# A change to a kernel

A Trainium2 kernel in raw Bass. Each change is traced through the code before it is run; then its result is given, and at the end why.

## The inputs

From the reference program:

~~~python
kernel_name = 'mk_prb_d1_jaxref_r8_866db7'
~~~

The reference program's inputs, by name, type and shape:

~~~text
L0_attn_x: float32 [8, 512, 128]
L0_attn_w_qkv: float32 [128, 3072]
L0_attn_w_out: float32 [1024, 128]
L0_attn_b_out: float32 [128]
L0_attn_logit_scale: float32 [16, 1, 1]
L0_ffn_Wqkv: float32 [6, 128, 3072]
L0_ffn_q_scale: float32 [6, 64]
L0_ffn_k_scale: float32 [6, 64]
L0_ffn_Wo: float32 [6, 1024, 128]
L0_ffn_ln_g: float32 [6, 128]
L0_ffn_ln_b: float32 [6, 128]
L0_ffn_W1: float32 [6, 128, 682]
L0_ffn_b1: float32 [6, 682]
L0_ffn_W2: float32 [6, 341, 128]
L0_ffn_b2: float32 [6, 128]
~~~

## The kernel

This version passes the check below. Parts that the changes do not touch are left out, as marked.

~~~python
from contextlib import ExitStack
import numpy as np
import concourse.bass as bass
from concourse import mybir
P = 128
ALU = mybir.AluOpType
ACT = mybir.ActivationFunctionType
F32 = mybir.dt.float32
I32 = mybir.dt.int32
BF16 = mybir.dt.bfloat16
X = mybir.AxisListType.X
DIM = 128
H, DH = 16, 64
PAIRS = H // 2
INNER = H * DH
WIN = 32
KEYS = 2 * WIN
CST = 3 * 128 + KEYS
SEQ = 512
NU = SEQ // P
NW = P // WIN
QK_SCALE = 8.0
MAX_LOG_SCALE = float(np.log(1.0 / 0.01))
NORM_FLOOR = 1e-24
EPS = 1e-5
FH = int(DIM * 4 * 2 / 3)
CH = [P, P, FH - 2 * P]
NC = len(CH)
ONES_ROW = 96
NEG = -1e30
RS = 11
RS_POOL = 12
STEPS = PAIRS * NU
NB_ = 8
FOLD = {(0, 3): 0, (1, 0): 1, (1, 2): 2, (1, 3): 3}
class Turn:
    def __init__(self, l, b, c, v, first=False, last=False):
        self.l, self.b, self.c, self.v, self.first, self.last = l, b, c, v, first, last
        self.static = isinstance(b, int)
# ... lines 40 to 55 left out
    def turn_of(self, b, c):
        return self.static and self.b == b and self.c == c
    def batch(self, d):
        return (self.b + d) % NB_ if self.static else self.b + d
def build(nc, x_in, consts, a_logit, a_bout, a_wqk, a_wv, a_wo, l_wqk, l_wv, l_wo, l_scale, l_w1, l_w2, l_small, out, xd, accd):
    NB = x_in.shape[0]
    L = l_w1.shape[0]
    NBLK = NB * NU
    assert NB == NB_ and L % 2 == 0
    x_dram = x_in.rearrange("b (k p) d -> p (b k) d", p=P)
    out_dram = out.rearrange("b (k p) d -> b p k d", p=P)
    with ExitStack() as ctx:
        def sb(name, shape, dt=F32):
            return ctx.enter_context(nc.sbuf_tensor(name, shape, dt))
        credits = {}
        def sem(name, credit=0):
            s = ctx.enter_context(nc.semaphore(name))
            credits[name] = (s, credit)
            return s
        def at(name, n):
            return n + credits[name][1]
        x = sb("x", [P, NBLK * DIM])
        acc = sb("acc", [P, NBLK * DIM])
        xnT = sb("xnT", [P, SEQ])
        xs = sb("xs", [P, NU, DIM])
        xT = sb("xT", [P, 2, DIM])
        zero = sb("zero", [WIN, DIM])
        xw = sb("xw", [P, NU, NW, DIM])
# ... lines 84 to 87 left out
        qT = sb("qT", [P, PAIRS, P])
        kpad = sb("kpad", [P, H, WIN + SEQ])
        es = sb("es", [P, INNER])
        pn = sb("pn", [P, INNER])
        pT = sb("pT", [P, PAIRS, P])
        y = sb("y", [P, H, P])
        wm = sb("wm", [P, 4 * INNER])
        wv = sb("wv", [P, PAIRS, DIM])
        wo = sb("wo", [P, PAIRS, DIM])
        cst = sb("cst", [P, CST])
        tab = sb("tab", [P, 2, NU, 2, DH])
        tabl = sb("tabl", [P, 2, NU, 2, DH])
        qks = sb("qks", [P, 2, DH])
# ... lines 101 to 105 left out
        rt = sb("rt", [P, 2 * H])
        mx = sb("mx", [P, H])
        den = sb("den", [P, H])
        rden = sb("rden", [P, H])
        sc = sb("sc", [P, H])
# ... lines 111 to 120 stand in the diff
        srn = sb("srn", [P, 2, NU, 2])
        amx = sb("amx", [P, NU, 2])
        anm = sb("anm", [P, NU, 2])
        aden = sb("aden", [P, NU, 2])
        ardn = sb("ardn", [P, NU, 2])
        fhalf = sb("fhalf", [P, NU])
        frn = sb("frn", [P, NU])
        frt = sb("frt", [P, NU])
        xsh = sb("xsh", [P, NU, DIM])
        w1 = sb("w1", [P, 2 * FH])
        w1s = sb("w1s", [P, 2 * FH])
        w2 = sb("w2", [P, NC, DIM])
        sm = sb("sm", [P, 2 + 2 * NC])
        b1s = sb("b1s", [P, 2 * NC])
        fh = sb("fh", [P, NC, SEQ])
        ident = cst[:, 0:P]
        t1 = t12[:, 0:2 * INNER]
        t2 = t12[:, 2 * INNER:4 * INNER]
# ... lines 139 to 144 stand in the diff
        qTA, kTA = (qk[:].rearrange("p (i v c) -> p i v c", i=2, v=2)[:, i] for i in range(2))
        sqA = sq[:, 0:INNER]
        vA = y[:].rearrange("p (v k) d -> p v k d", v=4)
        oTA = es[:].rearrange("p (v c) -> p v c", v=2)
        xnn = pn[:, 0:SEQ]
        fnt = xnT[:]
        fg = qk[:, 0:SEQ]
        fxn = qk[:, 3 * SEQ:4 * SEQ]
        ps = ctx.enter_context(nc.psum_tensor("ps", [P, 8 * 512], F32))
        def bank(n, w=1):
            return ps[:, 512 * n:512 * (n + w)]
        pool0, pool1, pool2, pool3 = bank(0, 2), bank(2, 2), bank(4, 2), bank(6, 2)
        ps_x = bank(1)
# ... lines 158 to 163 stand in the diff
        s_w1 = sem("s_w1")
        s_w2 = sem("s_w2")
        s_xd = sem("s_xd")
        s_accd = sem("s_accd")
        s_accr = sem("s_accr")
        s_wqs = sem("s_wqs")
        s_avg = sem("s_avg")
        s_mask = sem("s_mask")
        s_row = sem("s_row")
        s_zero = sem("s_zero")
        s_sc = sem("s_sc")
        s_m = sem("s_m")
        s_msb = sem("s_msb")
        s_tab = sem("s_tab")
        s_rs = sem("s_rs")
        l_fl = sem("l_fl")
        l_gs = sem("l_gs")
# ... lines 181 to 187 stand in the diff
        a_xtsb = sem("a_xtsb")
        a_p = sem("a_p")
        a_qk = sem("a_qk")
        a_sq = sem("a_sq")
        a_ss = sem("a_ss")
# ... lines 193 to 197 left out
        a_dev = sem("a_dev")
# ... lines 199 to 207 left out
        a_e = sem("a_e")
# ... lines 209 to 221 left out
        l_xt = sem("l_xt")
# ... lines 223 to 254 left out
        f_zero = sem("f_zero")
# ... lines 256 to 272 left out
        def keys(odd, u):
            rows = slice(odd * DH, (odd + 1) * DH)
            return (kpad[rows].rearrange("p (a s) c -> p a s c", s=2)[:, :, odd, WIN + u * P:WIN + (u + 1) * P],
                    pool2[rows].rearrange("p (h c) -> p h c", h=PAIRS))
        def layers(eng, turn):
            def layer(l, v, first=False, last=False):
                for b in range(-1 if first else 0, 2):
                    for c in range(NU):
                        turn(Turn(l, b, c, v, first, last))
                with eng.Fori(2, NB - 1) as b:
                    for c in range(NU):
                        turn(Turn(l, b, c, v, first, last))
                for b in range(NB - 1, NB + 2 if last else NB):
                    for c in range(NU):
                        turn(Turn(l, b, c, v, first, last))
            layer(0, 0, first=True)
            with eng.Fori(0, L // 2 - 1) as pair:
                layer(pair * 2 + 1, 1)
                layer(pair * 2 + 2, 0)
            layer(L - 1, 1, last=True)
        def periods(b, first, last):
            for a in range(-2 if first else 0, PAIRS + 3 if last else PAIRS):
                yield a, b * PAIRS + a, lambda d, a=a: (not first or a + d >= 0) and (not last or a + d < PAIRS)
        def all_batches(eng, attend):
            attend(0, True, False)
            with eng.Fori(1, NB - 1) as b:
                attend(b, False, False)
            attend(NB - 1, False, True)
        def past(eng, s, n):
# ... lines 302 to 309 stand in the diff
        def slot(h):
            return h % 2 * PAIRS + h // 2
        def heads(ap, n):
            return ap.rearrange("p (h d) -> p h d", h=n)
        def newton(pool, done, count, root, half, tmp, steps=range(RS_POOL)):
            const = c15[:, 0:root.shape[-1]]
            for step in steps:
                to, a, b, op = ((tmp, root, root, ALU.mult), (tmp, tmp, half, ALU.mult),
                                (tmp, const, tmp, ALU.subtract), (root, root, tmp, ALU.mult))[step % 4]
# ... lines 319 to 351 stand in the diff
                sp.dma_start(wqkL[v], layer_row(l_wqk, l)).then_inc(s_wq, 16)
            def layer_value_output(l):
                sp.dma_start(wv[:].rearrange("p h d -> p (h d)"), layer_row(l_wv, l)).then_inc(s_wvo, 16)
                sp.dma_start(wo[:].rearrange("p h d -> p (h d)"), layer_row(l_wo, l)).then_inc(s_wvo, 16)
            def layer_scales(l):
                sp.dma_start(qks[:].rearrange("p a d -> p (a d)"),
                             l_scale[bass.ds(l, 1)].rearrange("a n -> (a n)").partition_broadcast(P)).then_inc(s_wqs, 16)
# ... lines 359 to 361 left out
            def layer_down(l):
                sp.dma_start(w2[:].rearrange("p c d -> p (c d)"), layer_row(l_w2, l)).then_inc(s_w2, 16)
            def store_tokens(b):
                rows = x[:, bass.ds(b * SEQ, SEQ)].rearrange("p (k d) -> p k d", k=NU)
                to = xd[bass.ds(b, 1)].rearrange("a n d -> (a n) d")
# ... lines 367 to 375 stand in the diff
            sp.wait_ge(s_zero, 1)
            for b in range(NB):
                sp.dma_start(xd[b, 0:WIN], zero[:]).then_inc(s_xd, 16)
                sp.dma_start(xd[b, WIN:WIN + 1, DH:DIM], zero[0:1, DH:DIM]).then_inc(s_xd, 16)
            def store_sums(b):
                sp.wait_ge(a_acc, (b + 1) * PAIRS)
                sp.dma_start(accd[:, b * SEQ:(b + 1) * SEQ], acc[:, b * SEQ:(b + 1) * SEQ]).then_inc(s_accd, 16)
            for b in range(NB):
                if b >= 2:
                    store_sums(b - 2)
                sp.wait_ge(a_xcp, at("a_xcp", b + 1))
                store_tokens(b)
            sp.wait_ge(a_p, 2 * NB * PAIRS)
            layer_projection(0, 0)
            store_sums(NB - 2)
            sp.wait_ge(s_xd, 64 * NB)
# ... lines 392 to 401 stand in the diff
                        sp.wait_ge(l_xt, NU)
                    rows = xd[bass.ds(s.batch(1), 1)].rearrange("a n d -> (a n) d")
                    sp.dma_start(xs[:, c], rows[WIN + c * P:WIN + (c + 1) * P]).then_inc(l_xs[c], 16)
                if c == 2 and s.ffn(2) and not s.finishes():
                    sp.wait_ge(s_xd, 32 * (2 * NB + s.f2 + 1))
                if s.has(3):
                    u = (c + 3) % NU
                    rows = xd[bass.ds(s.batch(c > 0), 1)].rearrange("a n d -> (a n) d")
                    for twice in range(2):
                        for old in range(2):
                            lo = twice * KEYS + (1 - old) * WIN
                            key0 = u * P + (1 - old) * WIN
                            sp.dma_start(xw[lo:lo + WIN, u],
                                         rows[key0:key0 + P].rearrange("(w k) d -> k w d", w=NW)).then_inc(l_xw[u], 16)
                if s.turn_of(0, 0) and not s.last:
                    sp.wait_ge(s_m, (s.l + 1) * NU)
# ... lines 418 to 423 stand in the diff
                if s.turn_of(1, 2) and not s.first:
                    sp.wait_ge(f_o, s.l * NB)
                    layer_down(s.l)
                if s.turn_of(1, 2) and s.last:
                    sp.wait_ge(l_o, s.l * NBLK)
                    sp.dma_start(wm[:], accd[:]).then_inc(s_accr, 16)
                if s.turn_of(NB - 1, 0) and not s.last:
                    sp.wait_ge(f_bs, s.l + 1)
                    layer_up(s.l + 1)
                if c == 1 and s.ffn(2):
                    if s.finishes():
                        b = s.batch(-2)
                        sp.wait_ge(s_fin, b + 1)
                        sp.dma_start(out_dram[bass.ds(b, 1)].rearrange("b p k d -> p (b k) d"),
                                     x[:, bass.ds(b * SEQ, SEQ)].rearrange("p (k d) -> p k d", k=NU)).then_inc(s_out, 16)
# ... lines 439 to 441 left out
                if c == 3 and s.has(0):
                    b = s.batch(0)
                    rows = x[:, bass.ds(b * SEQ, SEQ)].rearrange("p (k d) -> p k d", k=NU)
                    sp.wait_ge(l_x, t + 1)
                    sp.dma_start(xsh[:, :, 0:DH], rows[:, :, 0:DH]).then_inc(f_ld, 16)
                    sp.dma_start(xsh[1:P, :, DH:DIM], rows[0:P - 1, :, DH:DIM]).then_inc(f_ld, 16)
                    sp.dma_start(xsh[0:1, 1:NU, DH:DIM], rows[P - 1:P, 0:NU - 1, DH:DIM]).then_inc(f_ld, 16)
            layers(sp, turn)
            sp.wait_ge(s_out, 16 * NB)
        @block.gpsimd
        def _(pool):
            nc.gpsimd.memset(zero[:], 0.0).then_inc(s_zero, 1)
            nc.gpsimd.memset(c15[:], 1.5).then_inc(s_avg, 1)
            pool.wait_ge(s_avg, 1)
            def copy_batch(b):
                pool.wait_ge(a_xn, b + 1)
                nc.gpsimd.tensor_copy(x[:, bass.ds(b * SEQ, SEQ)], xnn).then_inc(a_xcp, 1)
            def attend(b, first, last):
                for a, i, has in periods(b, first, last):
                    for j in range(NU):
# ... lines 462 to 466 left out
                        if has(0 if j else -1):
                            t, v = i * NU + j - 1, (j - 1) % NU
                            pool.wait_ge(a_rd, t + 1)
                            nc.gpsimd.tensor_tensor(eA[:, v], eA[:, v], ardn[:, v].unsqueeze(2).to_broadcast([P, 2, SEQ]),
                                                    ALU.mult).then_inc(a_pn, 1)
                        if a == 5 and j == 0 and not last:
# ... lines 473 to 475 left out
            pool.wait_ge(a_acc, NB * PAIRS)
            nc.gpsimd.memset(kpad[:], 0.0).then_inc(s_zero, 1)
            def turn(s):
                c, t = s.c, s.t
                if s.has(1):
                    pool.wait_ge(l_rd, t + 2)
                    past(pool, l_pt, t + 1)
                    nc.gpsimd.tensor_tensor(heads(pn[:], H), heads(es[:], H),
                                            rden[:].unsqueeze(2).to_broadcast([P, H, KEYS]), ALU.mult).then_inc(l_p, 1)
                if s.has(3):
                    pool.wait_ge(l_rq, t + 4)
                    nc.gpsimd.tensor_tensor(t1[:, 0:INNER], t1[:, 0:INNER], t2[:, 0:INNER], ALU.add).then_inc(l_rotq, 1)
                    pool.wait_ge(l_rk, t + 4)
                    nc.gpsimd.tensor_tensor(t1[:, INNER:2 * INNER], t1[:, INNER:2 * INNER], t2[:, INNER:2 * INNER],
                                            ALU.add).then_inc(l_rotk, 1)
                    pool.wait_ge(l_gs, t + 4)
                    newton(pool, l_rs, t + 3, rn[:], ss[:], rt[:])
                if c == 0 and s.ffn(1):
                    n = s.f1
                    pool.wait_ge(f_gs, n + 1)
                    newton(pool, f_rs, n, frn[:], fhalf[:], frt[:])
                    past(pool, f_xt, n)
                    nc.gpsimd.tensor_tensor(heads(fnt, NU), xsh[:], agg[:, :, 0:1].to_broadcast([P, NU, DIM]),
                                            ALU.subtract).then_inc(f_dv, 1)
                    pool.wait_ge(f_dv, n + 1)
                    pool.wait_ge(f_rs, (n + 1) * RS_POOL)
                    nc.gpsimd.tensor_tensor(heads(fnt, NU), heads(fnt, NU), frn[:].unsqueeze(2).to_broadcast([P, NU, DIM]),
                                            ALU.mult).then_inc(f_xn, 1)
# ... lines 504 to 510 stand in the diff
            act.wait_ge(s_sc, 1)
            act.activation(sc[:], sc[:], ACT.Exp).then_inc(s_sc, 1)
            act.wait_ge(s_sc, 2)
            def copy_tokens(b):
                act.wait_ge(a_xt, b + 1)
                act.activation(xnT[:], ps_a, ACT.Copy).then_inc(a_xtsb, 1)
            def attend(b, first, last):
                for a, i, has in periods(b, first, last):
                    for j in range(NU):
                        if a == 6 and j == 0 and not last:
                            copy_tokens(b + 1)
                        if j == 1 and has(1):
                            act.wait_ge(a_tq, i + 2)
                            act.activation(qTA[:, (a + 1) % 2], ps_a, ACT.Copy).then_inc(a_qT, 1)
                        if j == 1 and has(2):
# ... lines 526 to 528 left out
                            act.activation(qkA[:, a % 2, 0:2].rearrange("p u c -> p (u c)"), ps_b, ACT.Copy).then_inc(a_qk, 1)
                        if j == 3 and has(2):
# ... lines 531 to 533 left out
                            act.activation(vA[:, (a + 2) % 4].rearrange("p k d -> p (k d)"), ps_b, ACT.Copy).then_inc(a_vsb, 1)
                        if has(-1 if j < 2 else 0):
                            n, v = i * NU + j - 2, (j - 2) % NU
                            p = n // NU if isinstance(n, int) else i - (j < 2)
# ... lines 538 to 540 left out
                            act.activation(pTA[:, (a - (j < 2)) % 2, 0, :, v * P:(v + 1) * P],
                                           ps_pt.rearrange("p (k q) -> p k q", k=NU), ACT.Copy).then_inc(a_pT0, 1)
                        if j == 1 and has(2):
# ... lines 544 to 546 left out
                            act.activation(sqA[:, 0:SEQ], qkA[:, a % 2, 0:2].rearrange("p u c -> p (u c)"),
                                           ACT.Square).then_inc(a_sq, 1)
                        if j == 2 and has(2):
                            n = i + 2
                            act.wait_ge(a_p, n * 2 + 2)
                            act.activation(qkA[:, a % 2, 2:4].rearrange("p u c -> p (u c)"), ps_a, ACT.Copy).then_inc(a_qk, 1)
                            act.wait_ge(a_qk, n * 2 + 2)
                            act.activation(sqA[:, SEQ:2 * SEQ], qkA[:, a % 2, 2:4].rearrange("p u c -> p (u c)"),
                                           ACT.Square).then_inc(a_sq, 1)
                        if has(0):
                            t = i * NU + j
                            act.wait_ge(a_nm, t + 1)
                            past(act, a_pt1, t - 3)
                            for h in range(2):
# ... lines 561 to 566 stand in the diff
                return act.activation(y[:].rearrange("p (a s) (w q) -> p s w a q", s=2, w=NW)[:, odd],
                                      src.rearrange("p (w a q) -> p w a q", w=NW, a=PAIRS), ACT.Copy)
            def gelu(n, c, layer):
                if c == 0:
                    act.wait_ge(f_bs, layer)
                act.wait_ge(f_u, n * NC + (c + 1))
                past(act, f_h, n * NC + c)
                act.activation(fg[0:CH[c], :], bank(7)[0:CH[c], :], ACT.Gelu,
                               bias=b1s[0:CH[c], NC + c:NC + c + 1]).then_inc(f_g, 1)
            def turn(s):
# ... lines 577 to 581 left out
                if s.has(2):
                    act.wait_ge(l_tq, t + 3)
                    past(act, l_s, t + 2)
                    act.activation(qT[:].rearrange("p h c -> p (h c)"), pool0, ACT.Copy).then_inc(l_qT, 1)
                    act.wait_ge(l_tk, t + 3)
                    act.activation(*keys(0, (c + 2) % NU), ACT.Copy)
                    act.activation(*keys(1, (c + 2) % NU), ACT.Copy).then_inc(l_kT, 1)
                part = fold_part(s)
                if part is not None:
                    n, v, q = part
                    act.wait_ge(s_m, n * NU + q + 1)
                    act.activation(mhL[v][:, q * 4:(q + 1) * 4].rearrange("p h d -> p (h d)"), ps_x, ACT.Copy).then_inc(s_msb, 1)
                if c == 0 and s.ffn(2):
                    gelu(s.f2, 2, None)
                if c == 1 and s.ffn(1):
                    act.wait_ge(f_xt, s.f1 + 1)
                    act.activation(fxn, bank(6), ACT.Copy).then_inc(f_T, 1)
                if c >= 2 and s.ffn(1):
                    gelu(s.f1, c - 2, s.l + (0 if s.first_batch() else 1))
                if s.has(1):
                    act.wait_ge(l_pt, t + 2)
                    past(act, l_y, t + 1)
                    act.activation(pT[:].rearrange("p h c -> p (h c)"), pool2, ACT.Copy).then_inc(l_pT, 1)
                if s.has(4):
                    act.wait_ge(l_xt, t + 5)
                    past(act, l_pk, t + 3)
                    act.activation(xT[:, c % 2], ps_x[:, 0:P], ACT.Copy).then_inc(l_xT, 1)
# ... lines 609 to 616 left out
                if s.has(4):
                    act.wait_ge(l_pq, t + 5)
                    past(act, l_ss, t + 4)
                    act.activation(sq[:, 0:INNER], pool3, ACT.Square).then_inc(l_sqq, 1)
            act.wait_ge(s_zero, 2)
# ... lines 622 to 659 stand in the diff
            def attend(b, first, last):
                for a, i, has in periods(b, first, last):
                    for j in range(NU):
                        if j == 0 and has(-3):
                            n = i - 3
                            tokens = acc[:, bass.ds((b - (a < 3)) * SEQ, SEQ)]
                            dve.wait_ge(a_o, n + 1)
                            if (a - 3) % PAIRS == 0:
# ... lines 668 to 670 left out
                            nc.vector.tensor_tensor(tokens, tokens, ps_b, ALU.add).then_inc(a_acc, 1)
# ... lines 672 to 676 left out
                        if has(0 if j else -1):
                            t, v = i * NU + j - 1, (j - 1) % NU
                            dve.wait_ge(a_e, t + 1)
                            nc.vector.reciprocal(ardn[:, v], aden[:, v]).then_inc(a_rd, 1)
                        if has(0):
                            t = i * NU + j
                            dve.wait_ge(a_s, t + 1)
                            nc.vector.tensor_reduce(amx[:, j], bank(j % 2 * 2, 2).rearrange("p (s k) -> p s k", s=2), X,
# ... lines 685 to 688 left out
                            nc.vector.scalar_tensor_tensor(out=anm[:, j], in0=amx[:, j], scalar=-1.0, in1=srn[:, a % 2, j],
                                                           op0=ALU.mult, op1=ALU.mult).then_inc(a_nm, 1)
# ... lines 691 to 701 left out
                        if j == 2 and has(1):
                            n, v = i + 1, (a + 1) % 2
                            c = (a + 1) % PAIRS
                            root = arn[:].rearrange("p (u c) -> p u c", u=NU)
                            dve.wait_ge(a_rs, (n + 1) * RS_POOL)
                            nc.vector.tensor_tensor(srn[:, v], root[:, :, 0:2], sc[:, 2 * c:2 * c + 2].unsqueeze(1)
                                                    .to_broadcast([P, NU, 2]), ALU.mult).then_inc(a_sr, 1)
                            keysA = qkA[:, v, :, P:2 * P].rearrange("p u (h d) -> p u h d", h=2)
                            nc.vector.tensor_tensor(keysA, keysA, root[:, :, 2:4].unsqueeze(3).to_broadcast([P, NU, 2, DH]),
                                                    ALU.mult).then_inc(a_kn, 1)
                        if j == 3 and has(2):
                            n = i + 2
                            dve.wait_ge(a_sq, 2 * n + 2)
                            nc.vector.tensor_reduce(ass[:], heads(sqA, NU * 4), X, ALU.add).then_inc(a_ss, 1)
                            dve.wait_ge(a_ss, n + 1)
                            nc.vector.tensor_scalar(ass[:], ass[:], NORM_FLOOR, 0.5, ALU.max, ALU.mult).then_inc(a_fl, 1)
# ... lines 718 to 726 stand in the diff
                nc.vector.tensor_tensor(tabl[:, 0].rearrange("p b c d -> p b (c d)"), tab[:, 0].rearrange("p b c d -> p b (c d)"),
                                        qks[:].rearrange("p c d -> p (c d)").unsqueeze(1).to_broadcast([P, NU, 2 * DH]),
                                        ALU.mult)
                for lo, hi in ((0, DH // 2), (DH // 2, 0)):
                    t = nc.vector.tensor_tensor(tabl[:, 1, :, :, lo:lo + DH // 2], tab[:, 1, :, :, lo:lo + DH // 2],
                                                qks[:, :, hi:hi + DH // 2].unsqueeze(1).to_broadcast([P, NU, 2, DH // 2]),
                                                ALU.mult)
                t.then_inc(s_tab, 1)
                dve.wait_ge(s_tab, l + 1)
            def rotate(i, u, src, done):
                half = slice(i * INNER, (i + 1) * INNER)
                q3, t13, t23 = heads(src, H), heads(t1[:, half], H), heads(t2[:, half], H)
                nc.vector.tensor_tensor(t13, q3, tabl[:, 0, u, i].unsqueeze(1).to_broadcast([P, H, DH]), ALU.mult)
                for lo, hi in ((0, DH // 2), (DH // 2, 0)):
                    sine = nc.vector.tensor_tensor(
                        t23[:, :, lo:lo + DH // 2], q3[:, :, hi:hi + DH // 2],
                        tabl[:, 1, u, i, lo:lo + DH // 2].unsqueeze(1).to_broadcast([P, H, DH // 2]), ALU.mult)
                sine.then_inc(done, 1)
            def statistics(n):
                dve.wait_ge(f_ld, (n + 1) * 48)
                for k in range(NU):
# ... lines 748 to 754 stand in the diff
                dve.wait_ge(f_mv, n + 1)
                nc.vector.tensor_scalar(fhalf[:], agg[:, :, 1], EPS, 0.5, ALU.add, ALU.mult).then_inc(f_hv, 1)
                dve.wait_ge(f_hv, n + 1)
                nc.vector.tensor_scalar(frn[:].bitcast(I32), fhalf[:].bitcast(I32), -0.5, float(0x5F3759DF - (1 << 22)),
                                        ALU.mult, ALU.add).then_inc(f_gs, 1)
            def gate(n, c):
                dve.wait_ge(f_g, n * NC + (c + 1))
                if c == 0:
                    past(dve, f_o, n)
                nc.vector.scalar_tensor_tensor(out=fh[0:CH[c], c], in0=bank(6)[0:CH[c], :], scalar=b1s[0:CH[c], c:c + 1],
                                               in1=fg[0:CH[c], :], op0=ALU.add, op1=ALU.mult).then_inc(f_h, 1)
            def ffn_bias(l):
                dve.wait_ge(s_w1, (l + 1) * 32)
                past(dve, f_u, l * NB * NC)
                nc.vector.tensor_scalar(w1s[:], w1[:], sm[:, 0:1], None, ALU.mult).then_inc(f_w, 1)
                dve.wait_ge(f_b, l + 1)
                for half in range(2):
                    c0 = half * NC
                    nc.vector.tensor_tensor(b1s[:, c0:c0 + NC - 1], sm[:, 2 + c0:1 + c0 + NC], ps_x[:, c0:c0 + NC - 1], ALU.add)
                    last = nc.vector.tensor_tensor(b1s[0:CH[-1], c0 + NC - 1:c0 + NC], sm[0:CH[-1], 1 + c0 + NC:2 + c0 + NC],
                                                   ps_x[0:CH[-1], c0 + NC - 1:c0 + NC], ALU.add)
                last.then_inc(f_bs, 1)
                dve.wait_ge(f_bs, l + 1)
            def turn(s):
                c, t = s.c, s.t
                if s.has(1):
                    dve.wait_ge(l_e, t + 2)
                    nc.vector.tensor_reduce(den[:], heads(es[:], H), X, ALU.add).then_inc(l_den, 1)
                    dve.wait_ge(l_den, t + 2)
                    nc.vector.reciprocal(rden[:], den[:]).then_inc(l_rd, 1)
                if s.turn_of(NB - 1, 1) and not s.last:
                    scale_tables(s.l + 1)
                if s.has(3):
# ... lines 788 to 793 left out
                    nc.vector.tensor_reduce(ss[:], heads(sq[:], 2 * H), X, ALU.add).then_inc(l_ss, 1)
                    dve.wait_ge(l_ss, t + 4)
                    nc.vector.tensor_scalar(ss[:], ss[:], NORM_FLOOR, 0.5, ALU.max, ALU.mult).then_inc(l_fl, 1)
                    dve.wait_ge(l_fl, t + 4)
                    nc.vector.tensor_scalar(rn[:].bitcast(I32), ss[:].bitcast(I32), -0.5, float(0x5F3759DF - (1 << 22)),
                                            ALU.mult, ALU.add).then_inc(l_gs, 1)
                if c == 0 and s.ffn(1):
                    statistics(s.f1)
                if s.has(0):
                    dve.wait_ge(l_o, t + 1)
                    xb = x[:, bass.ds((s.b * NU + c) * DIM, DIM)]
                    nc.vector.tensor_tensor(xb, xb, ps_o, ALU.add).then_inc(l_x, 1)
                if c == 0 and s.ffn(2):
                    gate(s.f2, 2)
                if c == 1 and s.ffn(2):
                    n = s.f2
                    dve.wait_ge(f_o, n + 1)
                    xb = x[:, bass.ds(s.batch(-2) * SEQ, SEQ)]
                    nc.vector.tensor_tensor(xb, xb, bank(7), ALU.add).then_inc(f_x, 1)
                    if s.finishes():
                        dve.wait_ge(f_x, n + 1)
                        dve.wait_ge(s_accr, 16)
                        nc.vector.tensor_tensor(xb, xb, wm[:, bass.ds(s.batch(-2) * SEQ, SEQ)], ALU.add).then_inc(s_fin, 1)
                if s.turn_of(1, 1):
# ... lines 818 to 820 left out
                if s.has(2):
                    dve.wait_ge(l_s, t + 3)
                    nc.vector.tensor_reduce(mx[:], heads(pool1, H), X, ALU.max).then_inc(l_mx, 1)
                    dve.wait_ge(l_mx, t + 3)
                    past(dve, l_p, t + 2)
                    nc.vector.tensor_tensor(heads(es[:], H), heads(pool1, H),
                                            mx[:].unsqueeze(2).to_broadcast([P, H, KEYS]), ALU.subtract).then_inc(l_sub, 1)
                if s.has(3):
                    dve.wait_ge(l_rs, (t + 4) * RS_POOL)
                    dve.wait_ge(l_rotq, t + 4)
                    dve.wait_ge(l_rotk, t + 4)
                    past(dve, l_tk, t + 3)
                    nc.vector.tensor_tensor(heads(qn[:], 2 * H), heads(t1, 2 * H),
                                            rn[:].unsqueeze(2).to_broadcast([P, 2 * H, DH]), ALU.mult).then_inc(l_qn, 1)
            scale_tables(0)
# ... lines 836 to 850 stand in the diff
                                         wqkL[v][:, i * INNER + s * 512:i * INNER + (s + 1) * 512], start=True, stop=True)
                return m
            def transposes(i, pool, src):
# ... lines 854 to 863 stand in the diff
                for u in range(NU):
                    t = nc.tensor.transpose(ps_a[:, u * P:(u + 1) * P], xnn[:, u * P:(u + 1) * P], ident)
                t.then_inc(a_xt, 1)
            def attend(b, first, last):
                for a, i, has in periods(b, first, last):
                    for j in range(NU):
                        if has(0):
# ... lines 871 to 874 left out
                            past(pe, a_e, t - 1)
                            for h in range(2):
                                rows = slice(h * DH, (h + 1) * DH)
                                m = nc.tensor.matmul(bank(j % 2 * 2 + h), qTA[rows, a % 2, j * P:(j + 1) * P], kTA[rows, a % 2],
                                                     start=True, stop=True)
                            m.then_inc(a_s, 1)
                        if a == 6 and j == 0 and not last:
# ... lines 882 to 891 left out
                        if has(-2 if j < 2 else -1):
# ... lines 893 to 899 left out
                            for h in range(2):
                                cols = slice(h * DH, (h + 1) * DH)
# ... lines 902 to 938 left out
                        if j < 2 and has(2):
                            n, c = i + 2, (a + 2) % PAIRS
                            if j == 0:
                                if (a + 2) % PAIRS == 0:
                                    pe.wait_ge(a_xtsb, b + (1 if first and a < 0 else 2))
                                past(pe, a_acc, i - 2)
                                past(pe, a_vsb, n)
                            elif has(1):
# ... lines 947 to 952 left out
                        if j == 3 and has(-2):
# ... lines 954 to 956 left out
                                pe.wait_ge(a_vsb, i + 3)
                            else:
                                past(pe, a_acc, n)
                            for u in range(NU):
# ... lines 961 to 966 stand in the diff
                for w in range(NW):
                    for odd in range(2):
                        rows = slice(odd * KEYS, (odd + 1) * KEYS)
                        m = nc.tensor.matmul(pools[odd][:, w * PAIRS * WIN:(w + 1) * PAIRS * WIN], xw[rows, u, w],
                                             pT[rows, :, w * WIN:(w + 1) * WIN], start=True, stop=True)
                return m
            def ffn_transpose(n):
                pe.wait_ge(f_xn, n + 1)
                past(pe, f_h, n * NC)
                for k in range(NU):
                    t = nc.tensor.transpose(bank(6)[:, k * P:(k + 1) * P], fnt[:, k * P:(k + 1) * P], ident)
                t.then_inc(f_xt, 1)
            def ffn_up(n, c):
                pe.wait_ge(f_T, n + 1)
                past(pe, f_x, n)
                past(pe, f_h, n * NC + c)
                for half in range(2):
                    m = nc.tensor.matmul(bank(6 + half)[0:CH[c], :],
                                         w1s[:, half * FH + c * P:half * FH + c * P + CH[c]], fxn, start=True, stop=True)
                m.then_inc(f_u, 1)
            def ffn_down(n):
                pe.wait_ge(f_h, (n + 1) * NC)
                for k in range(NU):
                    for c in range(NC):
                        rows = P if c < NC - 1 else ONES_ROW + 1
                        m = nc.tensor.matmul(bank(7)[:, k * DIM:(k + 1) * DIM], fh[0:rows, c, k * P:(k + 1) * P],
                                             w2[0:rows, c], start=(c == 0), stop=(c == NC - 1))
                m.then_inc(f_o, 1)
            def ffn_bias(l):
                pe.wait_ge(s_w1, (l + 1) * 32)
                for half in range(2):
                    for c in range(NC):
                        col = half * NC + c
                        m = nc.tensor.matmul(ps_x[0:CH[c], col:col + 1],
                                             w1[:, half * FH + c * P:half * FH + c * P + CH[c]], sm[:, 1:2], start=True, stop=True)
                m.then_inc(f_b, 1)
            def turn(s):
# ... lines 1004 to 1013 left out
                if s.has(0):
# ... lines 1015 to 1018 left out
                    if s.turn_of(0, 0):
                        pe.wait_ge(s_msb, (s.l + 1) * NU)
# ... lines 1021 to 1057 left out
                if s.has(4):
                    pe.wait_ge(l_xs[c], (s.l * NB + s.b + 2) * 16)
# ... lines 1060 to 1062 left out
                    if part is not None:
                        n, v, q = part
                        pe.wait_ge(s_msb, n * NU + q + 1)
                    if s.turn_of(1, 1):
                        pe.wait_ge(f_bs, s.l + 1)
                    nc.tensor.transpose(ps_x[:, 0:P], xs[:, c], ident).then_inc(l_xt, 1)
                if s.has(2):
# ... lines 1070 to 1081 left out
                    for a in range(PAIRS):
# ... lines 1083 to 1088 left out
                if s.has(1):
                    u = (c + 1) % NU
                    pe.wait_ge(l_pT, t + 2)
                    pe.wait_ge(l_xw[u], (s.l * NB + s.b + (2 if c == 3 else 1)) * 64)
# ... lines 1093 to 1096 left out
                if s.has(4):
                    if c == 0 and s.ffn(2):
                        pe.wait_ge(f_h, (s.f2 + 1) * NC)
# ... lines 1100 to 1103 left out
                    if c >= 2 and s.ffn(1):
                        pe.wait_ge(f_h, s.f1 * NC + (c - 1))
                    pe.wait_ge(l_xT, t + 5)
                    if s.turn_of(NB - 1, 0):
                        pe.wait_ge(s_wq, (s.l + 2) * 16)
                    if s.turn_of(-1, 0):
                        pe.wait_ge(s_wq, 16)
                        pe.wait_ge(a_acc, NB * PAIRS)
                    project(xT[:, c % 2], 0, s.ahead, pool3).then_inc(l_pq, 1)
                    if s.has(2):
                        pe.wait_ge(l_sub, t + 3)
                    else:
# ... lines 1116 to 1121 stand in the diff
    r = (row % WIN)[:, None]
    key = np.arange(KEYS)[None, :]
    first = (row >= WIN)[:, None]
    inside = (r <= key) & (key <= r + WIN) & (~first | (key >= WIN))
    mask = np.where(inside, 0.0, NEG)
    q = np.arange(P)[None, :]
    mine = q % WIN == r
    selects = [np.where(first, mine & (q < WIN), mine & (q >= WIN)), mine & ~first]
    half = np.arange(0, DH, 2, dtype=np.float32)
    inv_freq = (np.float32(1.0) / np.float32(10000.0) ** (half / np.float32(DH))).astype(np.float32)
    t = np.arange(SEQ, dtype=np.float32)
    freqs = t[:, None] * inv_freq[None, :]
    freqs = np.concatenate([freqs, freqs], -1)
    base = (half + np.float32(0.4 * DH)) / np.float32(1.4 * DH)
    scale = base[None, :] ** ((t - SEQ // 2) / np.float32(WIN // 2))[:, None]
    scale = np.concatenate([scale, scale], -1)
    sign = np.where(np.arange(DH) < DH // 2, -1.0, 1.0)
    cos, sin = np.cos(freqs), np.sin(freqs) * sign
    tables = np.stack([np.stack([cos * scale, cos / scale], 1), np.stack([sin * scale, sin / scale], 1)])
    tables = tables.reshape(2, NU, P, 2, DH).transpose(2, 0, 1, 3, 4).reshape(P, -1)
    return np.ascontiguousarray(np.concatenate([np.eye(P), mask] + selects + [tables], 1).astype(np.float32))
def pairs_of_heads(w):
    lead = w.shape[:-2]
    n = w.shape[-1]
    w = w.reshape(*lead, PAIRS, P, n)
    return np.ascontiguousarray(np.moveaxis(w, -3, -2)).reshape(*lead, P, PAIRS * n)
def kernel(**inputs):
# ... lines 1149 to 1155 left out
    w2p = np.zeros((L, NC * P, DIM), np.float32)
    w2p[:, 0:FH] = w2
    w2p[:, (NC - 1) * P + ONES_ROW] = get["L0_ffn_b2"]
    small = np.zeros((L, P, 2 + 2 * NC), np.float32)
# ... lines 1160 to 1185 left out
    xd = nc.dram_tensor("tokens_dram", [x_in.shape[0], WIN + SEQ + WIN, DIM], F32, kind="Internal").ap()
# ... lines 1187 to 1190 left out
~~~

## The check

Each version is built for the chip and then run in the instruction-level simulator with its race detector on. The run must end, and the outputs must be finite and agree with the reference within bounds. A version can fail by a data race, a semaphore race, a deadlock, NaN or inf, wrong values, a read of memory that it has not written, or a refusal by the build. The simulator fills memory that was never written with NaN and refuses most reads of bytes that still belong to an earlier tile. The race detector takes semaphore waits and drains, with what follows from them, as order. Queue order serves between TensorE's matmuls and transposes, except in the row-tile case below; on another engine it does not order a compute instruction's write after an earlier compute instruction's read, whatever the distance. It also counts as data races, when nothing orders them, two engines on one PSUM bank and 32-partition quadrant, reads included; two matmuls from different row tiles of one tiling mode into one bank and quadrant; and two Pool instructions in which different Q7 cores both read or both write the same 16 partitions, the cores being counted from each operand's start partition. A wait on an engine's compute instruction covers its earlier compute instructions. Most reads of SBUF or PSUM bytes last written under another tensor's name are refused, padding included.

## Change 1, to the kernel above

~~~diff
--- before.py
+++ after.py
@@ -111,10 +111,7 @@
         boutb = sb("boutb", [P, DIM])
         st = sb("st", [P, NU, 6])
         agg = sb("agg", [P, NU, 2])
-        mv = sb("mv", [P, NBLK, 2])
-        av = sb("av", [P, NBLK])
-        rstd = sb("rstd", [P, NBLK])
-        artmp = sb("artmp", [P, NBLK])
+        gap = sb("gap", [P, NU])
         ass = sb("ass", [P, NU * 4])
         arn = sb("arn", [P, NU * 4])
         art = sb("art", [P, NU * 4])
@@ -139,6 +136,7 @@
         wqkL = (wm[:, 0:2 * INNER], acc[:, 0:2 * INNER])
         mhL = tuple(a[:, 2 * INNER:4 * INNER].rearrange("p (h d) -> p h d", h=H) for a in (wm, acc))
         wqkA = wqkL[0].rearrange("p (a c) -> p a c", a=PAIRS)
+        wv0, wo0 = (a.rearrange("p u w d -> p (u w d)") for a in (xw[:, 0:2], xw[:, 2:4]))
         eA = t12[:].rearrange("p (j s k) -> p j s k", j=NU, s=2)
         pTA = kpad[:].rearrange("p h c -> p (h c)")[:, 0:4 * NU * SEQ].rearrange("p (v s k q) -> p v s k q", v=2, s=2, k=NU)
         qkA = qn[:].rearrange("p (v u c) -> p v u c", v=2, u=NU)
@@ -158,6 +156,9 @@
         ps_pt, ps_y, ps_a, ps_b = bank(4), bank(5), bank(6), bank(7)
         ps_o = ps[:, 0:DIM]
         s_ld = sem("s_ld")
+        s_x0 = sem("s_x0")
+        s_x = sem("s_x")
+        s_wv0 = sem("s_wv0")
         s_wa = sem("s_wa")
         s_wq = sem("s_wq")
         s_wvo = sem("s_wvo")
@@ -181,7 +182,6 @@
         l_rs = sem("l_rs")
         a_st = sem("a_st")
         a_mv = sem("a_mv")
-        a_mvc = sem("a_mvc", 1)
         a_xn = sem("a_xn")
         a_xcp = sem("a_xcp", 1)
         a_xt = sem("a_xt")
@@ -302,8 +302,6 @@
             if not (isinstance(n, int) and n <= 0):
                 eng.wait_ge(s, n)
         def fold_part(s):
-            if s.static and s.b == -1:
-                return 0, 0, s.c
             if s.static and not s.last and (s.b, s.c) in FOLD:
                 return s.l + 1, 1 - s.v, FOLD[s.b, s.c]
             return None
@@ -319,33 +317,25 @@
                 if step:
                     pool.wait_ge(done, count * RS_POOL + step)
                 nc.gpsimd.tensor_tensor(to, a, b, op).then_inc(done, 1)
-        def rsqrt(src, dst, tmp, calls, pre, const):
-            steps = [0]
-            def link(ins):
-                steps[0] += 1
-                ins.then_inc(s_rs, 1)
-                if steps[0] < RS:
-                    nc.vector.wait_ge(s_rs, calls * RS + steps[0])
-            link(nc.vector.tensor_scalar(src[1], src[0], const, None, pre))
-            v = src[1]
-            link(nc.vector.tensor_scalar(dst.bitcast(I32), v.bitcast(I32), -0.5, float(0x5F3759DF), ALU.mult, ALU.add))
-            for _ in range(3):
-                link(nc.vector.scalar_tensor_tensor(out=tmp, in0=dst, scalar=-0.5, in1=dst, op0=ALU.mult, op1=ALU.mult))
-                link(nc.vector.tensor_tensor(tmp, tmp, v, ALU.mult))
-                link(nc.vector.scalar_tensor_tensor(out=dst, in0=tmp, scalar=1.5, in1=dst, op0=ALU.add, op1=ALU.mult))
         block = ctx.enter_context(nc.Block())
         @block.sync
         def _(sp):
             for s, credit in credits.values():
                 if credit:
                     sp.sem_inc(s, credit)
+            def load_tokens(b, done):
+                sp.dma_start(acc[:, b * SEQ:(b + 1) * SEQ].rearrange("p (k d) -> p k d", k=NU),
+                             x_dram[:, b * NU:(b + 1) * NU, :]).then_inc(done, 16)
+            load_tokens(0, s_x0)
             sp.dma_start(cst[:], consts[:, 0:CST]).then_inc(s_ld, 16)
+            sp.dma_start(wqkL[0], a_wqk).then_inc(s_wa, 16)
+            sp.dma_start(wv[:].rearrange("p h d -> p (h d)"), a_wv).then_inc(s_wa, 16)
+            sp.dma_start(boutb[:], a_bout.partition_broadcast(P)).then_inc(s_ld, 16)
             sp.dma_start(sc[:], a_logit.partition_broadcast(P)).then_inc(s_ld, 16)
-            sp.dma_start(boutb[:], a_bout.partition_broadcast(P)).then_inc(s_ld, 16)
+            sp.dma_start(wo[:].rearrange("p h d -> p (h d)"), a_wo).then_inc(s_wa, 16)
+            for b in range(1, NB):
+                load_tokens(b, s_x)
             sp.dma_start(tab[:].rearrange("p a b c d -> p (a b c d)"), consts[:, CST:]).then_inc(s_ld, 16)
-            for b in range(NB):
-                sp.dma_start(acc[:, b * SEQ:(b + 1) * SEQ].rearrange("p (k d) -> p k d", k=NU),
-                             x_dram[:, b * NU:(b + 1) * NU, :]).then_inc(s_ld, 16)
             def layer_row(ap, l):
                 return ap[bass.ds(l, 1)].rearrange("a p n -> (a p) n")
             def layer_projection(l, v):
@@ -367,9 +357,8 @@
                 sp.dma_start(to[WIN:WIN + SEQ, 0:DH].rearrange("(k p) d -> p k d", p=P), rows[:, :, 0:DH]).then_inc(s_xd, 16)
                 sp.dma_start(to[WIN + 1:WIN + SEQ + 1, DH:DIM].rearrange("(k p) d -> p k d", p=P),
                              rows[:, :, DH:DIM]).then_inc(s_xd, 16)
-            sp.dma_start(wqkL[0], a_wqk).then_inc(s_wa, 16)
-            sp.dma_start(wv[:].rearrange("p h d -> p (h d)"), a_wv).then_inc(s_wa, 16)
-            sp.dma_start(wo[:].rearrange("p h d -> p (h d)"), a_wo).then_inc(s_wa, 16)
+            sp.dma_start(wv0, l_wv[0]).then_inc(s_wv0, 16)
+            sp.dma_start(wo0, l_wo[0]).then_inc(s_wv0, 16)
             layer_up(0)
             layer_down(0)
             layer_scales(0)
@@ -392,10 +381,10 @@
             sp.wait_ge(f_zero, 1)
             def turn(s):
                 c, t = s.c, s.t
+                if s.turn_of(-1, 1):
+                    sp.wait_ge(s_m, NU)
                 if s.turn_of(-1, 2):
                     store_sums(NB - 1)
-                    layer_value_output(0)
-                    sp.wait_ge(s_accd, 16 * NB)
                 if s.has(4):
                     past(sp, l_y, t)
                     if s.first and s.turn_of(0, 0):
@@ -418,6 +407,8 @@
                     layer_value_output(s.l + 1)
                 if s.turn_of(0, 3) and not s.last:
                     past(sp, l_pk, s.l * NBLK)
+                    if s.first:
+                        sp.wait_ge(s_accd, 16 * NB)
                     layer_projection(s.l + 1, 1 - s.v)
                     sp.wait_ge(s_tab, s.l + 1)
                     layer_scales(s.l + 1)
@@ -504,7 +495,7 @@
             layers(pool, turn)
         @block.scalar
         def _(act):
-            act.wait_ge(s_ld, 16 * (4 + NB))
+            act.wait_ge(s_ld, 16 * 4)
             act.activation(mask[:], cst[:, P:P + KEYS].unsqueeze(1).to_broadcast([P, H // 2, KEYS]),
                            ACT.Copy).then_inc(s_mask, 1)
             act.activation(msel[:].rearrange("p a q -> p (a q)"), cst[:, P + KEYS:CST], ACT.Copy).then_inc(s_mask, 1)
@@ -561,6 +552,10 @@
                                 e = act.activation(eA[:, j, h], bank(j % 2 * 2 + h), ACT.Exp, bias=anm[:, j, h:h + 1],
                                                    scale=srn[:, a % 2, j, h:h + 1], accum_out=aden[:, j, h:h + 1])
                             e.then_inc(a_e, 1)
+                        if last and a == PAIRS:
+                            act.wait_ge(s_m, j + 1)
+                            act.activation(mhL[0][:, j * 4:(j + 1) * 4].rearrange("p h d -> p (h d)"), bank(j),
+                                           ACT.Copy).then_inc(s_msb, 1)
             copy_tokens(0)
             all_batches(act, attend)
             def copy_y(odd, src):
@@ -622,38 +617,44 @@
             layers(act, turn)
         @block.vector
         def _(dve):
-            dve.wait_ge(s_ld, 16 * (4 + NB))
-            nc.vector.tensor_scalar(sc[:], sc[:], MAX_LOG_SCALE, None, ALU.min).then_inc(s_sc, 1)
-            nc.vector.memset(xsh[0:1, 0, DH:DIM], 0.0).then_inc(f_zero, 1)
-            nc.vector.memset(fh[DH:P, NC - 1], 0.0).then_inc(s_row, 1)
-            dve.wait_ge(s_row, 1)
-            nc.vector.memset(fh[ONES_ROW:ONES_ROW + 1, NC - 1], 1.0).then_inc(s_row, 1)
-            dve.wait_ge(s_sc, 2)
-            with dve.Fori(0, NB) as b:
+            def token_statistics(b):
+                if isinstance(b, int):
+                    dve.wait_ge(s_x0, 16)
                 for u in range(NU):
-                    if u == 0:
-                        dve.wait_ge(a_mvc, at("a_mvc", b))
                     stat = nc.vector.bn_stats(st[:, u], acc[:, bass.ds(b * SEQ + u * P, P)])
                 stat.then_inc(a_st, 1)
                 dve.wait_ge(a_st, b + 1)
-                nc.vector.memset(rt[:, 0:NU], 0.0)
+                nc.vector.memset(gap[:], 0.0)
                 for u in range(NU):
                     stat = nc.vector.bn_aggr(agg[:, u], st[:, u])
                 stat.then_inc(a_mv, 1)
-                dve.wait_ge(a_mv, at("a_mv", b + 1))
-                nc.vector.tensor_copy(mv[:, bass.ds(b * NU, NU)], agg[:]).then_inc(a_mvc, 1)
-            dve.wait_ge(a_mvc, at("a_mvc", NB))
-            rsqrt((mv[:, :, 1], av[:]), rstd[:], artmp[:], 0, ALU.add, EPS)
-            dve.wait_ge(s_rs, RS)
+            def token_scales(b, steps):
+                v, root, tmp = fhalf[:], frn[:], frt[:]
+                for k in steps:
+                    if k == 0:
+                        dve.wait_ge(a_mv, b + 1)
+                        ins = nc.vector.tensor_scalar(v, agg[:, :, 1], EPS, None, ALU.add)
+                    else:
+                        dve.wait_ge(s_rs, b * RS + k)
+                        if k == 1:
+                            ins = nc.vector.tensor_scalar(root.bitcast(I32), v.bitcast(I32), -0.5, float(0x5F3759DF),
+                                                          ALU.mult, ALU.add)
+                        elif k % 3 == 2:
+                            ins = nc.vector.scalar_tensor_tensor(out=tmp, in0=root, scalar=-0.5, in1=root, op0=ALU.mult, op1=ALU.mult)
+                        elif k % 3 == 0:
+                            ins = nc.vector.tensor_tensor(tmp, tmp, v, ALU.mult)
+                        else:
+                            ins = nc.vector.scalar_tensor_tensor(out=root, in0=tmp, scalar=1.5, in1=root, op0=ALU.add, op1=ALU.mult)
+                    ins.then_inc(s_rs, 1)
             def normalize_tokens(b):
                 tokens = acc[:, bass.ds(b * SEQ, SEQ)]
                 dve.wait_ge(a_xcp, at("a_xcp", b))
                 past(dve, a_xt, b)
-                nc.vector.tensor_tensor(heads(xnn, NU), heads(tokens, NU),
-                                        mv[:, bass.ds(b * NU, NU), 0:1].to_broadcast([P, NU, DIM]), ALU.subtract).then_inc(a_dev, 1)
+                nc.vector.tensor_tensor(heads(xnn, NU), heads(tokens, NU), agg[:, :, 0:1].to_broadcast([P, NU, DIM]),
+                                        ALU.subtract).then_inc(a_dev, 1)
                 dve.wait_ge(a_dev, b + 1)
-                nc.vector.tensor_tensor(heads(xnn, NU), heads(xnn, NU),
-                                        rstd[:, bass.ds(b * NU, NU)].unsqueeze(2).to_broadcast([P, NU, DIM]),
+                dve.wait_ge(s_rs, (b + 1) * RS)
+                nc.vector.tensor_tensor(heads(xnn, NU), heads(xnn, NU), frn[:].unsqueeze(2).to_broadcast([P, NU, DIM]),
                                         ALU.mult).then_inc(a_xn, 1)
                 nc.vector.tensor_tensor(heads(tokens, NU), heads(tokens, NU), boutb[:].unsqueeze(1).to_broadcast([P, NU, DIM]),
                                         ALU.add).then_inc(a_b, 1)
@@ -718,9 +719,23 @@
                             dve.wait_ge(a_fl, n + 1)
                             nc.vector.tensor_scalar(arn[:].bitcast(I32), ass[:].bitcast(I32), -0.5,
                                                     float(0x5F3759DF - (1 << 22)), ALU.mult, ALU.add).then_inc(a_gs, 1)
+                        if a == 2 and j == 1 and not last:
+                            token_statistics(b + 1)
+                        if a == 3 and not last:
+                            token_scales(b + 1, range(3 * j, min(3 * j + 3, RS)))
                         if a == 4 and j == 1 and not last:
                             normalize_tokens(b + 1)
+            token_statistics(0)
+            token_scales(0, range(RS))
+            dve.wait_ge(s_ld, 16 * 4)
             normalize_tokens(0)
+            nc.vector.tensor_scalar(sc[:], sc[:], MAX_LOG_SCALE, None, ALU.min).then_inc(s_sc, 1)
+            nc.vector.memset(xsh[0:1, 0, DH:DIM], 0.0).then_inc(f_zero, 1)
+            nc.vector.memset(fh[DH:P, NC - 1], 0.0).then_inc(s_row, 1)
+            dve.wait_ge(s_row, 1)
+            nc.vector.memset(fh[ONES_ROW:ONES_ROW + 1, NC - 1], 1.0).then_inc(s_row, 1)
+            dve.wait_ge(s_sc, 2)
+            dve.wait_ge(s_x, 16 * (NB - 1))
             all_batches(dve, attend)
             def scale_tables(l):
                 dve.wait_ge(s_wqs, (l + 1) * 16)
@@ -748,7 +763,7 @@
                     stat = nc.vector.bn_stats(st[:, k], xsh[:, k])
                 stat.then_inc(f_st, 1)
                 dve.wait_ge(f_st, n + 1)
-                nc.vector.memset(artmp[:, 0:NU], 0.0)
+                nc.vector.memset(gap[:], 0.0)
                 for k in range(NU):
                     stat = nc.vector.bn_aggr(agg[:, k], st[:, k])
                 stat.then_inc(f_mv, 1)
@@ -836,15 +851,21 @@
             layers(dve, turn)
         @block.tensor
         def _(pe):
-            def fold(n, q):
-                pe.wait_ge(s_wvo, (n + 1) * 32)
+            def products(q, a, b, to_bank):
                 for h in range(H):
                     to = slot(h)
                     if to // 4 == q:
                         rows = slice(h % 2 * DH, (h % 2 + 1) * DH)
-                        m = nc.tensor.matmul(ps_x[:, to % 4 * DIM:(to % 4 + 1) * DIM], wv[rows, h // 2], wo[rows, h // 2],
+                        m = nc.tensor.matmul(to_bank[:, to % 4 * DIM:(to % 4 + 1) * DIM], a[rows, h // 2], b[rows, h // 2],
                                              start=True, stop=True)
                 m.then_inc(s_m, 1)
+            def fold(n, q):
+                pe.wait_ge(s_wvo, n * 32)
+                products(q, wv, wo, ps_x)
+            def fold_first(q):
+                pe.wait_ge(s_wv0, 32)
+                pe.wait_ge(a_e, NB * STEPS - (q < 2))
+                products(q, wv0.rearrange("p (h d) -> p h d", h=PAIRS), wo0.rearrange("p (h d) -> p h d", h=PAIRS), bank(q))
             def project(src, i, v, pool):
                 for s in range(2):
                     m = nc.tensor.matmul(pool[:, s * 512:(s + 1) * 512], src,
@@ -854,10 +875,7 @@
                 for a in range(PAIRS):
                     t = nc.tensor.transpose(pool[:, a * P:(a + 1) * P], src[:, i * INNER + a * P:i * INNER + (a + 1) * P], ident)
                 return t
-            pe.wait_ge(s_ld, 16 * (4 + NB))
-            pe.wait_ge(s_avg, 1)
-            pe.wait_ge(s_mask, 2)
-            pe.wait_ge(s_row, 2)
+            pe.wait_ge(s_ld, 16 * 4)
             pe.wait_ge(s_wa, 48)
             def transpose_tokens(b):
                 pe.wait_ge(a_xn, b + 1)
@@ -961,6 +979,8 @@
                                 m = nc.tensor.matmul(ps_b[:, u * P:(u + 1) * P], oTA[:, a % 2, u * P:(u + 1) * P], wo[:, (a - 2) % PAIRS],
                                                      start=True, stop=True)
                             m.then_inc(a_o, 1)
+                        if last and a == PAIRS:
+                            fold_first(j)
             transpose_tokens(0)
             all_batches(pe, attend)
             def windows_times(u, pools):
@@ -1116,6 +1136,10 @@
                         past(pe, l_rk, t + 4)
                         past(pe, l_sqk, t + 4)
                     project(xT[:, c % 2], 1, s.ahead, pool1).then_inc(l_pk, 1)
+            pe.wait_ge(s_avg, 1)
+            pe.wait_ge(s_mask, 2)
+            pe.wait_ge(s_row, 2)
+            pe.wait_ge(s_msb, NU)
             layers(pe, turn)
 def constants():
     row = np.arange(P) % KEYS
~~~

### Trace

1. Hunks in order.
 - Tiles: `mv`, `av`, `rstd`, `artmp` go and `gap` [P,4] comes.
 - Aliases `wv0`, `wo0` over `xw`.
 - Semaphores `s_x0`, `s_x`, `s_wv0` come and `a_mvc` goes.
 - `fold_part` loses its b=-1 case, and `rsqrt` goes.
 - SP loads are reordered and split. `wv0` and `wo0` are loaded, and `layer_value_output(0)` goes.
 - SP gets `wait_ge(s_m, NU)` at turn (-1,1). The wait `s_accd >= 16 * NB` moves from turn (-1,2) to turn (0,3).
 - ACT waits s_ld 64 and copies banks 0 to 3 into `mhL[0]` at a == PAIRS of the last batch.
 - DVE computes statistics per batch inside `attend`. `gap` replaces `artmp` in the FFN statistics.
 - PE gets `products` and `fold_first`; `fold` waits `n * 32`. The s_avg, s_mask and s_row waits move before `layers`, and an s_msb wait is added there.

2. Load counts. s_ld is raised by cst, boutb, sc and tab, which is 64, and ACT, DVE and PE all wait `16 * 4`. s_wa gets 48 and PE waits 48. s_x gets 7 × 16 and DVE waits `16 * (NB - 1)`. s_x0 gets 16. Every wait asks for a full total, so no partial DMA count can satisfy one.

3. Newton counts. RS is 11, and `range(3*j, min(3*j+3, RS))` gives 0-2, 3-5, 6-8 and 9-10. Step k waits `b * RS + k`. k = 1 seeds the root, 2, 5, 8 square it, 3, 6, 9 multiply by v, and 4, 7, 10 update the root: three rounds, the removed arithmetic. For b = 0, normalize waits 11; for b = 7, it waits 88.

4. Does batch b+1 overwrite `agg`, `frn` or `fhalf` while batch b still reads them? `agg` is read by the subtraction that raises a_dev, and `dve.wait_ge(a_dev, b + 1)` follows. The second product reads `frn`; before the next `token_scales`, DVE waits on its own later work, for example `dve.wait_ge(a_ss, n + 1)`, and that covers it. `st` is read by bn_aggr, which is covered by the a_mv wait at k = 0. In the layers, Pool touches `frn` and `frt` only after f_gs. These rewrites are ordered.

5. Start-up on DVE: is there a cycle? normalize_tokens(0) needs a_xcp at its credit of 1, which SP gives at once. Then s_sc reaches 1, ACT raises it to 2, and DVE proceeds. Pool needs a_xn, which is already issued. No cycle appears.

6. `fold_first`. STEPS is 32, so the a_e total is 256. t = 254 uses banks 0 and 1; t = 255 uses banks 2 and 3. q < 2 waits 255, and q = 2, 3 wait 256, so ACT's reads and the earlier DVE reductions of each bank are over. `slot` puts even heads in q = 0, 1 and odd heads in q = 2, 3, so each bank gets one row tile. ACT waits `s_m >= j + 1`, and `pe.wait_ge(s_msb, NU)` keeps the layers off those banks.

7. The `xw` alias. Each half holds 2 × 4 × 128 = 1024 columns, equal to PAIRS × DIM. The first xw load in the layers comes at (-1,1), where t + 3 = 0, provided `has` means the usual index range (its lines are left out). `wait_ge(s_m, NU)` stands ahead of it in the same turn. s_m needs nothing that SP issues later, so SP cannot block PE here.

8. Shifted counts. The first `layer_value_output` is now l = 1, raising s_wvo to 32, and `fold(1, q)` waits 32. s_m reaches 4 from fold_first and ACT waits 1 × 4 + q + 1 = 5 onwards, so the numbering agrees. Are `wv` and `wo` free at (0,0)? `store_sums(NB - 1)` at (-1,2) waits a_acc 64, after every attention matmul that reads them. They are free.

9. The moved s_accd wait. `store_sums(b)` reads `acc[:, b * SEQ:(b + 1) * SEQ]` by DMA. Which later writes hit `acc`? One is `wqkL[1]`, columns 0-2047, written by `layer_projection(1, 1)`; SP now waits `s_accd >= 128` just before it, which orders that write.

10. The other is `mhL[1]`, columns 2048-4095, written by ACT. FOLD[(0,3)] = 0, so at turn (0,3) of layer 0 ACT writes `mhL[1][:, 0:4]`, which is acc 2048-2559. Those are the bytes that store_sums(4) reads. Quarters 1 to 3 cover batches 5 to 7 at (1,0), (1,2) and (1,3).

11. What holds that ACT copy after the DMA's read? ACT waits `s_m >= 5`, from `fold(1, 0)`. PE waits `s_wvo >= 32`, from `layer_value_output(1)`, which SP issues at (0,0). Before the change SP had passed `wait_ge(s_accd, 16 * NB)` at (-1,2), ahead of that issue, so the chain carried the completion of all eight stores. Now (0,0) comes before the wait at (0,3), and the chain carries only their issue.

12. Could another signal at (0,3) bring it back? PE's `l_xs[3] >= 32` comes from an xs load that SP issues near the top of turn (0,3), above the s_accd wait. The xw loads stand above it too. What SP raises after it is s_wq, s_wqs and f_ld, and the printed consumers (`turn_of(NB - 1, 0)`, `scale_tables(s.l + 1)`, `statistics`) come after turn (0,3). The printed lines show no other s_accd wait; PE lines 1004-1062 are partly left out.

13. Does a later DMA's completion on SP's queue serve? SP does wait `s_xd >= 64 * NB`, and s_wvo itself belongs to a later load. The Trainium skill's DMA page says completion is not FIFO per issuing engine; it gives a later descriptor's completion as evidence that earlier reads on that same SDMA engine finished, and it names the completion semaphore as the ordering to use. The stated detector accepts semaphore waits. Whether it also models a DMA queue as in-order is not printed, which leaves some doubt. In time, the batch 4 store should be long finished, so its values would be right; the missing order remains.

14. Weighing. Arithmetic, counts, banks and the xw reuse close. An open place is ACT's first copy into `mhL[1]` against the store_sums(4) read of `acc`: the wait that ordered them now stands after the load that releases the copy and gates only SP. Wrong values or a hang look unlikely. The forecast is a data race in SBUF on `acc`, with a pass possible if same-queue DMA completion counts as order or a left-out line waits.

Verdict before the run: it fails with a data race (chance of passing: 33 in 100).

### Result

The version passed the check. It also gave the right result on a Trainium2 chip.

## Why change 1 passed

A near version failed with a data race:

~~~text
PsumBankConflict: PSUM bank conflict (core 0): PE WRITE(ps) and the earlier Activation READ(ps) both use PSUM bank 1, partitions 0-31, and nothing orders them: the earlier instruction is Activation instruction #1165 and engine PE is only synchronized with Activation instructions through #1164.
Prior Instruction I-7376 : ACT Activation wait:S[s_m]>=2 out=[dt.float32@wm_set+2560:[[4096, 128], [1, 512]]] in=[dt.float32@ps_set+512:[[4096, 128], [1, 512]], 0, 1, 0] func=ActivationFunctionType.Copy  update:S[s_msb]++1
[cut]
~~~

From that version to this one:

~~~diff
--- before.py
+++ after.py
@@ -1140,4 +1140,5 @@
             pe.wait_ge(s_mask, 2)
             pe.wait_ge(s_row, 2)
+            pe.wait_ge(s_msb, NU)
             layers(pe, turn)
 def constants():
~~~

The place where the near version broke is the reuse of PSUM bank 1. At `a == PAIRS` of the last batch `fold_first(j)` writes `bank(j)`, and ACT copies that bank into `mhL[0]`, raising s_msb. The layers then let PE write the same bank as `ps_x`.

The near version lacks only `pe.wait_ge(s_msb, NU)`. Its message names ACT's copy out of bank 1 (`s_m>=2`, output at wm_set+2560, which is 2048 + 512, the q = 1 quarter) against a PE write. PE was synchronized through #1164 while the copy is #1165. The message does not name the PE instruction; likely it is the layers' first `nc.tensor.transpose(ps_x[:, 0:P], xs[:, c], ident)`. With the line, PE waits for all four copies. The rule, no two engines on one bank and quadrant unless they are ordered, comes from the message and the PSUM page.

The `acc` hazard also closes. SP issues `store_sums(4)` before `store_tokens(6)`, then waits `s_xd >= 64 * NB` before any layer. By the Trainium skill's DMA page, a later completion on one engine's queue means earlier descriptors there have finished reading. Both DMAs span 128 partitions, hence all 16 engines. That the detector counts this likewise is likely, not shown.

The trace in hindsight. Step 13 went wrong. It quotes the DMA page's "not FIFO per issuing engine" and then sets aside the half that decides the case: a later descriptor's completion guarantees that an earlier one has finished reading. The hazard is a write after a DMA read, so finished reading is all it needs. Step 11's "carries only their issue" is false for that reason.

The printed code shows the link. In the store loop, `store_sums(b - 2)` precedes `store_tokens(b)`, so the batch 4 read precedes the b = 6 token stores; `sp.wait_ge(s_xd, 64 * NB)` follows, and `layer_value_output(1)` comes after it. s_wvo, s_m and ACT's wait for 5 inherit that order. Quarter 1, at (1,0), overwrites batch 5's sums and is ordered the same way, since `store_sums(5)` precedes `store_tokens(7)`. Quarters 2 and 3, at (1,2) and (1,3), come after PE's l_xs wait at (1,0), which needs a load that SP issues after the moved s_accd wait.

Step 14 ranked this hazard as the fault; the passing version does not have it. Step 6 did name the line that mattered for bank 1.

To carry over. When a completion wait is moved past a buffer's reuse, check whether the DMA only read that buffer and whether a later full-count wait on the same queue and engines already shows the read finished. When a prologue borrows PSUM banks, check that the next PE writer waits for the last evacuation.
